# A change to a kernel

A Trainium2 kernel in raw Bass. Each change is traced through the code before it is run; then its result is given, and at the end why.

## The inputs

From the reference program:

~~~python
kernel_name = 'mk_flamingo_gated_d4_seqx_r4_b9c0dd'
~~~

The reference program's inputs, by name, type and shape:

~~~text
x: float32 [4, 1024, 256]
ctx_768: float32 [4, 77, 192]
mask_BxS2_bk0: bool [4, 77]
g_xattn: float32 [4]
g_ffn: float32 [4]
L0_xattn_ln_x_g: float32 [192]
L0_xattn_ln_x_b: float32 [192]
L0_xattn_ln_l_g: float32 [256]
L0_xattn_ln_l_b: float32 [256]
L0_xattn_qn_g: float32 [64]
L0_xattn_kn_g: float32 [64]
L0_xattn_Wq: float32 [256, 256]
L0_xattn_Wkv: float32 [512, 192]
L0_xattn_Wlkv: float32 [512, 256]
L0_xattn_Wo: float32 [256, 256]
L0_xattn_bo: float32 [256]
L0_ffn_router_w: float32 [256, 8]
L0_ffn_router_b: float32 [8]
L0_ffn_expert_w: float32 [8, 256, 256]
L0_ffn_expert_b: float32 [8, 256]
L1_xattn_Wq: float32 [256, 256]
L1_xattn_bq: float32 [256]
L1_xattn_Wk: float32 [192, 256]
L1_xattn_bk: float32 [256]
L1_xattn_Wv: float32 [192, 256]
L1_xattn_bv: float32 [256]
L1_xattn_Wo: float32 [256, 256]
L1_xattn_bo: float32 [256]
L1_ffn_gate_w: float32 [256, 8]
L1_ffn_w1: float32 [8, 256, 128]
L1_ffn_w2: float32 [8, 128, 256]
L1_ffn_w3: float32 [8, 256, 128]
L2_xattn_Wq: float32 [256, 1024]
L2_xattn_Wkv: float32 [192, 2048]
L2_xattn_Wproj: float32 [1024, 256]
L2_xattn_bproj: float32 [256]
L2_ffn_kernel: float32 [256, 256]
L2_ffn_bias: float32 [256]
L2_ffn_a: float32 [256, 16]
L2_ffn_b: float32 [16, 256]
L3_xattn_Wq: float32 [256, 256]
L3_xattn_bq: float32 [256]
L3_xattn_Wk: float32 [192, 256]
L3_xattn_bk: float32 [256]
L3_xattn_Wv: float32 [192, 256]
L3_xattn_bv: float32 [256]
L3_xattn_W1: float32 [256, 512]
L3_xattn_b1: float32 [512]
L3_xattn_W2: float32 [512, 256]
L3_xattn_b2: float32 [256]
L3_ffn_router_w: float32 [8, 256]
L3_ffn_w1: float32 [8, 256, 1024]
L3_ffn_b1: float32 [8, 1024]
L3_ffn_w2: float32 [8, 1024, 256]
L3_ffn_b2: float32 [8, 256]
~~~

## The kernel

This version passes the check below. Parts that the changes do not touch are left out, as marked.

~~~python
from contextlib import ExitStack, contextmanager
import concourse.bass as bass
from concourse import mybir
F32 = mybir.dt.float32
BF16 = mybir.dt.bfloat16
U8 = mybir.dt.uint8
U32 = mybir.dt.uint32
ALU = mybir.AluOpType
ACT = mybir.ActivationFunctionType
AX = mybir.AxisListType
P = 128
B, S, D = 4, 1024, 256
T = S // P
DK = D // P
BLK = 512
NB = S // BLK
TB = BLK // P
M = 77
# ... lines 19 to 21 left out
H0, DH0 = 4, 64
H1, DH1 = 16, 16
H2, DH2 = 16, 64
G = DK
HG = H1 // G
GM = HG * M
CH = [(c * P, min(P, GM - c * P)) for c in range((GM + P - 1) // P)]
# ... lines 29 to 44 left out
def flamingo_kernel(nc, a, out, upto=8):
    ctx = ExitStack()
    with ctx:
        named = []
        def sb(name, shape, dt=F32, stack=ctx):
            named.append(name)
            name = name if stack is ctx else f"{name}_{len(named)}"
            return stack.enter_context(nc.sbuf_tensor(name, shape, dt))
        def sem(name):
            return ctx.enter_context(nc.semaphore(name))
        psum = ctx.enter_context(nc.psum_tensor("psum", [P, 8 * 512], F32))
        def bank(i, n=512):
            return psum[:, 512 * i:512 * i + n]
# ... lines 58 to 64 left out
        def stage(name, count):
# ... lines 66 to 70 left out
                def _(sp):
                    sp.sem_clear(range(old[0].num, old[-1].num + 1))
# ... lines 73 to 76 left out
        ident = sb("ident", [P, P])
        ones_bf = sb("ones_bf", [1, P], BF16)
        ones_f = sb("ones_f", [P, P])
        upper = sb("upper", [P, P])
        cols = sb("cols", list(a["cols"].shape))
        rows = sb("rows", list(a["rows"].shape))
        tg = sb("tg", [P, 8])
        neg_half = sb("neg_half", [P, 16])
        rank = sb("rank", [P, T, E])
# ... lines 86 to 92 stand in the diff
        slot = sb("slot", [P, B * T], U32)
        prob = sb("prob", [P, B * T])
        taken = sb("taken", [P, E])
        x = sb("x", [P, T, D])
        xn = sb("xn", [P, T, D])
        xT = sb("xT", [P, DK, S])
        ctxT = sb("ctxT", [P, 2, M])
        cnT = sb("cnT", [P, 2, M])
        ctx_rep = sb("ctx_rep", [P, 2, GM])
        zeros = xn
        arena = ExitStack()
        ctx.enter_context(arena)
        def wsb(name, shape):
            return arena.enter_context(nc.sbuf_tensor(name, shape, F32))
        w0_qkv = wsb("w0_qkv", [P, DK, 3 * D])
        w0_ckv = wsb("w0_ckv", [P, 2, 2 * D])
# ... lines 109 to 131 left out
        def col(name, k=0):
            return cols[:, COLS[name] + k:COLS[name] + k + 1]
        def row(name):
            return rows[:, ROWS[name] * D:(ROWS[name] + 1) * D]
        def load(eng, group, *pairs):
            loads[group] = (sem("load_" + group), 16 * len(pairs))
            for dst, src in pairs:
                eng.dma_start(dst, src).then_inc(loads[group][0], 16)
        def loaded(eng, group):
            eng.wait_ge(*loads[group])
        def chunked(dst, src):
# ... lines 143 to 145 left out
            return [(dst[:, 0, :], src[0:P, :]), (dst[0:n - P, 1, :], src[P:n, :])]
        with stage("prepare", 9) as (block, (zeroed, selected, tanhed, maxed, absmax, scaled,
                                              rounded, gates, cleared)):
            quant_tmp = ExitStack()
# ... lines 150 to 152 left out
            def _(sp):
# ... lines 154 to 156 left out
                load(sp, "w0", *chunked(w0_qkv, a["w0_qkv"]), *chunked(w0_ckv, a["w0_ckv"]),
# ... lines 158 to 174 left out
                sp.wait_ge(cleared, 1)
# ... lines 176 to 180 left out
            def _(pool):
                n = [0]
                def fill(ap, value):
                    pool.memset(ap, value).then_inc(zeroed, 1)
                    n[0] += 1
                fill(ident[:, :], 0.0)
                fill(upper[:, :], 1.0)
# ... lines 188 to 194 stand in the diff
                fill(neg_half[:, :], -0.5)
                fill(taken[:, :], 0.0)
                fill(ctxT[:, :, :], 1.0)
                for e in range(E):
                    fill(rank[:, :, e:e + 1], float(E - e))
                pool.wait_ge(zeroed, n[0])
                def choose(ap, op, value, base, pattern, mult):
                    pool.affine_select(out=ap, in_=ap, compare_op=op, fill=value, base=base, pattern=pattern,
                                       channel_multiplier=mult).then_inc(selected, 1)
                choose(ident[:, :], ALU.not_equal, 1.0, 0, [[-1, P]], 1)
                choose(upper[:, :], ALU.is_ge, 0.0, 0, [[1, P]], -1)
                choose(head_of_feature[:, :], ALU.is_ge, 0.0, 0, [[-DH1, HG]], 1)
# ... lines 207 to 215 stand in the diff
                pool.partition_all_reduce(kscale[:, 1:2], kscale[:, 0:1], P,
                                          bass.bass_isa.ReduceOp.max).then_inc(absmax, 1)
            @block.scalar
            def _(act):
                loaded(act, "cols")
                act.activation(tg[:, :], cols[:, COLS["gates"]:COLS["gates"] + 8], ACT.Tanh).then_inc(tanhed, 1)
            @block.vector
            def _(dve):
                dve.memset(zeros[:, :, :], 0.0).then_inc(cleared, 1)
                loaded(dve, "rows")
                dve.wait_ge(tanhed, 1)
                for name, g in GATED:
                    dve.tensor_scalar(row(name), row(name), tg[:, g:g + 1], None, ALU.mult).then_inc(gates, 1)
                loaded(dve, "kern")
                dve.tensor_reduce(kscale[:, 0:1], kern[:, :, :], AX.XY, ALU.max,
                                  apply_absolute_value=True).then_inc(maxed, 1)
                dve.wait_ge(absmax, 1)
                dve.tensor_scalar(kscale[:, 2:3], kscale[:, 1:2], 1.0 / 7.0, None, ALU.mult).then_inc(scaled, 1)
                dve.wait_ge(scaled, 1)
                dve.reciprocal(kscale[:, 3:4], kscale[:, 2:3]).then_inc(scaled, 1)
                dve.wait_ge(scaled, 2)
                dve.tensor_scalar(wq8[:, :, :], kern[:, :, :], kscale[:, 3:4], None, ALU.mult).then_inc(scaled, 1)
# ... lines 238 to 245 left out
                dve.tensor_scalar(wq8[:, :, :], wq8[:, :, :], kscale[:, 2:3], None, ALU.mult).then_inc(rounded, 1)
            quant_tmp.close()
        def tiles_of(c):
            return range(c * TB, (c + 1) * TB)
        def tok(t):
            return slice(t * P, (t + 1) * P)
        def blk(c):
            return slice(c * BLK, (c + 1) * BLK)
        def norm_stage(name, bias_row=None, double=False):
            with stage(name, 10) as (block, (stated, varied, added, powed, normed, turned, evac,
                                             biased, s2, s3)), ExitStack() as tmp:
# ... lines 257 to 261 left out
                def _(dve):
                    for r in range(rounds):
                        src = x if r == 0 else xn
                        if r:
                            dve.wait_ge(normed, T * r)
                        for t in range(T):
                            dve.bn_stats(st[:, t, :], src[:, t, :]).then_inc(stated, 1)
# ... lines 269 to 271 left out
                        dve.wait_ge(powed, r + 1)
                        for t in range(T):
                            dve.tensor_scalar(xn[:, t, :], src[:, t, :], mv[:, t, 0:1], rs[:, 1, t:t + 1],
                                              ALU.subtract, ALU.mult).then_inc(normed, 1)
# ... lines 276 to 288 left out
                def _(pe):
                    for c in range(NB):
                        for t in tiles_of(c):
                            pe.wait_ge(normed, T * (rounds - 1) + t + 1)
                            for k in range(DK):
                                pe.transpose(bank(DK * c + k)[:, tok(t % TB)], xn[:, t, tok(k)],
                                             ident[:, :]).then_inc(turned, 1)
                @block.scalar
                def _(act):
                    for c in range(NB):
                        act.wait_ge(turned, DK * TB * (c + 1))
                        for k in range(DK):
                            if double:
                                act.activation(xT[:, k, blk(c)], bank(DK * c + k), ACT.Identity,
                                               bias=col("ln_l_b", k), scale=col("ln_l_g", k)).then_inc(evac, 1)
                            else:
                                act.activation(xT[:, k, blk(c)], bank(DK * c + k), ACT.Copy).then_inc(evac, 1)
        def project_stage(name, o_tok, w, group, chunks, gate, c0=0, count=T):
            with stage(name, 4) as (block, (turned, evac, summed, updated)), ExitStack() as tmp:
# ... lines 308 to 310 left out
                def _(pe):
                    loaded(pe, group)
                    def turn_tile(t):
                        if t >= 2:
                            pe.wait_ge(evac, per * (t - 1))
                        for k in range(chunks):
                            pe.transpose(bank(per * (t % 2) + k // 4)[:, tok(k % 4)], o_tok[:, t, tok(k)],
                                         ident[:, :]).then_inc(turned, 1)
# ... lines 319 to 341 left out
                def _(dve):
                    for t in range(count):
                        dve.wait_ge(summed, t + 1)
                        dve.scalar_tensor_tensor(out=x[:, c0 + t, :], in0=bank(6 + t % 2, D), scalar=tg[:, gate:gate + 1],
                                                 in1=x[:, c0 + t, :], op0=ALU.mult, op1=ALU.add).then_inc(updated, 1)
        def load_stage(b):
            with stage("load", 11) as (block, (xs, cs, ms, stated, added, powed, normed, masked, turned,
# ... lines 349 to 367 left out
                def _(dve):
# ... lines 369 to 372 left out
                    dve.wait_ge(powed, 1)
                    dve.tensor_scalar(c_nrm[:, :], c_tok[:, :], mv[:, 0:1], rs[:, 1:2], ALU.subtract,
                                      ALU.mult).then_inc(normed, 1)
                    dve.wait_ge(ms, 32)
                    dve.tensor_scalar(mask_col[:, :], col_u8[:, :], 1.0, LOW, ALU.subtract,
                                      ALU.mult).then_inc(masked, 1)
                    dve.tensor_scalar(mask_row[:, :], row_u8[:, :], 1.0, LOW, ALU.subtract,
                                      ALU.mult).then_inc(masked, 1)
                    dve.wait_ge(evac, 2)
                    dve.tensor_copy(ctx_rep[:, 0, :].rearrange("p (h m) -> p h m", m=M),
                                    ctxT[:, 0, :].unsqueeze(1).to_broadcast([P, HG, M])).then_inc(rep, 1)
                    dve.tensor_copy(ctx_rep[0:C1 + 1, 1, :].rearrange("p (h m) -> p h m", m=M),
                                    ctxT[0:C1 + 1, 1, :].unsqueeze(1).to_broadcast([C1 + 1, HG, M])
                                    ).then_inc(rep, 1)
                @block.gpsimd
                def _(pool):
                    pool.wait_ge(stated, 2)
                    pool.tensor_scalar(rs[:, 0:1], mv[:, 1:2], EPS, None, ALU.add).then_inc(added, 1)
                    pool.wait_ge(added, 1)
                    pool.tensor_tensor(rs[:, 1:2], rs[:, 0:1], neg_half[0:M, 0:1], ALU.pow).then_inc(powed, 1)
                @block.tensor
                def _(pe):
                    pe.wait_ge(cs, 16)
                    pe.transpose(bank(0, M), c_tok[:, 0:P], ident[0:M, 0:M])
                    pe.transpose(bank(1, M)[0:C1, :], c_tok[:, P:C], ident[0:M, 0:M]).then_inc(turned, 1)
                    pe.wait_ge(normed, 1)
                    pe.transpose(bank(2, M), c_nrm[:, 0:P], ident[0:M, 0:M])
                    pe.transpose(bank(3, M)[0:C1, :], c_nrm[:, P:C], ident[0:M, 0:M]).then_inc(turned, 1)
                @block.scalar
                def _(act):
                    act.wait_ge(turned, 1)
                    act.activation(ctxT[:, 0, :], bank(0, M), ACT.Copy).then_inc(evac, 1)
                    act.activation(ctxT[0:C1, 1, :], bank(1, M)[0:C1, :], ACT.Copy).then_inc(evac, 1)
                    act.wait_ge(turned, 2)
                    act.activation(cnT[:, 0, :], bank(2, M), ACT.Identity, bias=col("ln_x_b", 0),
                                   scale=col("ln_x_g", 0)).then_inc(evac, 1)
                    act.activation(cnT[0:C1, 1, :], bank(3, M)[0:C1, :], ACT.Identity,
                                   bias=col("ln_x_b", 1)[0:C1, :], scale=col("ln_x_g", 1)[0:C1, :]).then_inc(evac, 1)
        NK0 = T + 1
        KEYS0 = S + M
# ... lines 413 to 425 stand in the diff
                    def turn_tile(j):
                        n = key_rows(j)
                        pe.wait_ge(normed, j + 1)
                        if j >= 2:
                            pe.wait_ge(evac, 2 * (j - 1))
                        first = 0 if j < T else DK
                        for i in range(first, 2 * DK):
                            mm = pe.transpose(bank(4 + j % 2)[:, i * P:i * P + n], qk[0:n, j % 2, tok(i)],
# ... lines 434 to 447 stand in the diff
                                mm = pe.matmul(bank(2 + j % 2, D), xT[:, k, tok(j)], w0_qkv[:, k, 2 * D:3 * D],
                                               start=(k == 0), stop=(k == DK - 1))
# ... lines 450 to 495 stand in the diff
                        h = 0 if j < T else H0
# ... lines 497 to 511 stand in the diff
                        pool.wait_ge(summed, j + 1)
                        pool.tensor_scalar(fl[0:n, j, h:], ss[0:n, j, h:], 1.0 / DH0, 1e-16, ALU.mult,
                                           ALU.max).then_inc(floored, 1)
# ... lines 515 to 542 stand in the diff
                                           start=True, stop=(w == 512))
# ... lines 544 to 639 stand in the diff
            chain(dve.tensor_reduce(best, value, AX.X, ALU.max))
            chain(dve.tensor_tensor(onehot, value, over(best), ALU.is_equal))
            chain(dve.tensor_tensor(onehot, onehot, rank[:, :, :], ALU.mult))
            chain(dve.tensor_reduce(order, onehot, AX.X, ALU.max))
            chain(dve.tensor_tensor(onehot, onehot, over(order), ALU.is_equal))
        def over(v):
            return v.unsqueeze(2).to_broadcast([P, T, E])
# ... lines 647 to 654 left out
        def moe0_stage():
            with stage("moe0", 10) as (block, (logged, centred, exped, step, weighted, turned, wt_ready,
                                               mm_done, added, bias_done)), ExitStack() as tmp:
# ... lines 658 to 663 left out
                PAIRS = E // 2
                NBK = 5
                @block.tensor
                def _(pe):
                    loaded(pe, "e0")
                    for t in range(T):
                        for k in range(DK):
                            mm = pe.matmul(bank(6)[:, E * t:E * (t + 1)], xT[:, k, tok(t)], r0[:, k, :],
                                           start=(k == 0), stop=(k == DK - 1))
                    mm.then_inc(logged, 1)
                    for t in range(T):
                        for p in range(PAIRS):
# ... lines 676 to 678 left out
                            for k in range(DK):
                                mm = pe.matmul(bank(n % NBK), xT[:, k, tok(t)], e0[:, k, 512 * p:512 * (p + 1)],
                                               start=(k == 0), stop=(k == DK - 1))
                            mm.then_inc(mm_done, 1)
                        if t == 0:
# ... lines 684 to 687 left out
                            mm.then_inc(turned, 1)
# ... lines 689 to 695 left out
                def _(act):
                    act.wait_ge(centred, 1)
                    act.activation(ex[:, :, :], lg[:, :, :], ACT.Exp).then_inc(exped, 1)
                    act.wait_ge(turned, 1)
# ... lines 700 to 734 left out
        def moe1_stage():
            with stage("moe1", 12) as (block, (logged, centred, exped, step, weighted, up_done, silued, gated_h,
# ... lines 737 to 746 left out
                PAIRS = E // 2
                N = T * PAIRS
# ... lines 749 to 788 left out
                def _(act):
# ... lines 790 to 792 left out
                    def evacuate(n):
                        act.wait_ge(turned, n + 1)
                        if n >= 2:
                            act.wait_ge(down, n - 1)
                        act.activation(gT[:, n % 2, :, :], bank(3 + n % 2, D).rearrange("p (i q) -> p i q", q=P),
                                       ACT.Copy).then_inc(evac, 1)
                    for n in range(N + 2):
                        if n < N:
# ... lines 801 to 804 left out
                            for i in range(2):
                                e = 2 * p + i
                                act.activation(sl[:, n % 2, i, :], bank(n % 3)[:, i * D:i * D + P], ACT.Silu,
                                               scale=wt[:, t, e:e + 1]).then_inc(silued, 1)
# ... lines 809 to 849 left out
        def small_prepare_stage(name, group, wq, wk, wv, bq, qT, qTb, kbd, kbdb, vbig):
            with stage(name, 7) as (block, (q_done, q_evac, k_done, k_evac, v_done, v_evac, ones_done)), \
# ... lines 852 to 876 left out
                def _(act):
                    for i in range(G * NB):
                        g, c = divmod(i, NB)
                        act.wait_ge(q_done, i + 1)
                        act.activation(qT[:, g, blk(c)], bank(i % 2), ACT.Identity,
                                       bias=col(bq, g)).then_inc(q_evac, 1)
# ... lines 883 to 904 left out
                def _(pool):
                    for g in range(G):
                        pool.tensor_copy(vbig[:, :, g, DH1::DH1 + 1], head_of_row[:, :, :])
                    for i in range(G * NB):
                        g, c = divmod(i, NB)
                        pool.wait_ge(q_evac, i + 1)
                        pool.tensor_copy(qTb[:, g, blk(c)], qT[:, g, blk(c)])
        def small_shift_stage(name, qTb, kbdb, shift, clip):
            with stage(name, 5) as (block, (scored, maxed, capped, turned, shifted)), ExitStack() as tmp:
                mx = sb("mx", [P, T, H1], stack=tmp)
# ... lines 915 to 948 left out
                def _(act):
                    for c in range(NB):
                        act.wait_ge(turned, c + 1)
                        act.activation(shift[:, blk(c)], bank(6 + c)[0:H1, :], ACT.Copy,
                                       scale=-1.0).then_inc(shifted, 1)
        def small_attend_stage(name, qT, kbd, vbig, shift, o_tok):
            with stage(name, 5) as (block, (sdone, edone, pv, recd, ok)), ExitStack() as tmp:
                NPT = 4
                pt = sb("pt", [P, NPT, BLK], stack=tmp)
                rc = sb("rc", [P, 2, TB, HG], stack=tmp)
# ... lines 959 to 1022 left out
                pt = sb("pt", [P, NPT, BLK], stack=tmp)
                rc = sb("rc", [P, 2, TB, HG], stack=tmp)
# ... lines 1025 to 1122 left out
                def _(act):
                    act.wait_ge(k_done, 1)
                    for i in range(2):
                        act.activation(kT[:, 4 * i:4 * i + 4, :], bank(i, 4 * M).rearrange("p (j m) -> p j m", m=M),
                                       ACT.Copy).then_inc(k_evac, 1)
                @block.vector
                def _(dve):
                    dve.memset(v_aug[:, :, DH2:DH2 + 1], 1.0)
                    for i in range(2):
                        dve.wait_ge(v_done, i + 1)
                        dve.tensor_copy(v_aug[:, 8 * i:8 * i + 8, 0:DH2],
                                        bank(2 + i)[0:M, :].rearrange("p (h d) -> p h d", d=DH2)).then_inc(v_evac, 1)
                @block.gpsimd
                def _(pool):
                    pool.wait_ge(k_evac, 2)
                    pool.tensor_copy(kTb[:, :, :], kT[:, :, :])
        def attend2_stage(c, qT, qTb, kT, kTb, v_aug, o_tok):
            with stage("attend2", 12) as (block, (q_done, q_evac, q_bf, scored, maxed, turned, shifted, sdone,
                                                  edone, pv, recd, ok)), ExitStack() as tmp:
                mx = sb("mx", [P, TB, H2], stack=tmp)
                shift = sb("shift", [H2, BLK], BF16, stack=tmp)
                NPT = 2
                pt = sb("pt", [M, NPT, BLK], stack=tmp)
                rc = sb("rc", [P, 2, TB], stack=tmp)
                HB = 4
                def head(h):
                    return slice(DH2 * (h % 2), DH2 * (h % 2) + DH2), h // 2
# ... lines 1150 to 1152 left out
                def _(pe):
# ... lines 1154 to 1184 left out
                    def values(h):
# ... lines 1186 to 1198 left out
                def _(act):
# ... lines 1200 to 1202 left out
                    for h in range(H2):
# ... lines 1204 to 1206 left out
                        act.activation(pt[:, h % NPT, :], bank(6 + h % 2)[0:M, :], ACT.Exp,
                                       scale=float(DH2) ** -0.5).then_inc(edone, 1)
# ... lines 1209 to 1250 left out
                def _(act):
                    for c in range(NB):
                        act.wait_ge(a_done, c + 1)
                        act.activation(lowT[:, c, :], bank(c)[0:16, :], ACT.Copy).then_inc(a_evac, 1)
                @block.vector
                def _(dve):
                    for t in range(T):
                        dve.wait_ge(summed, t + 1)
                        dve.scalar_tensor_tensor(out=x[:, t, :], in0=bank(2 + t % 4, D), scalar=tg[:, 6:7],
                                                 in1=x[:, t, :], op0=ALU.mult, op1=ALU.add).then_inc(updated, 1)
# ... lines 1261 to 1306 left out
                def _(dve):
                    for t in range(T):
                        dve.wait_ge(summed, t + 1)
                        dve.scalar_tensor_tensor(out=x[:, t, :], in0=bank(6 + t % 2, D), scalar=tg[:, 3:4],
                                                 in1=x[:, t, :], op0=ALU.mult, op1=ALU.add).then_inc(updated, 1)
# ... lines 1312 to 1317 left out
                before = sb("before", [P, T + 1, E], stack=tmp)
                cum = sb("cum", [P, T, E], stack=tmp)
                s1 = sb("s1", [P, 8, T], stack=tmp)
                to = sb("to", [P, T], U32, stack=tmp)
                @block.sync
                def _(sp):
                    sp.dma_start(residual.rearrange("(b t p) d -> b p t d", p=P, t=T)[bass.ds(b, 1)]
                                 .rearrange("o p t d -> p (o t) d"), x[:, :, :]).then_inc(saved, 16)
                    sp.wait_ge(saved, 16)
# ... lines 1327 to 1339 left out
                def _(act):
                    act.wait_ge(centred, 1)
                    act.activation(ex[:, :, :], lg[:, :, :], ACT.Exp).then_inc(exped, 1)
# ... lines 1343 to 1380 left out
                def _(pool):
                    pool.wait_ge(placed, 1)
                    for t in range(T):
                        pool.indirect_dma_start(out=slots_in, out_offset=bass.IndirectOffsetOnAxis(
                            ap=to[:, t:t + 1], axis=0), in_=xn[:, t, :], in_offset=None,
                            bounds_check=SLOTS - 1, oob_is_err=False).then_inc(sent, 16)
                    pool.wait_ge(sent, b * (16 * T) + 16 * T)
        def expert_stage(e, bufs, mine, nxt):
            w1, w2, b1, b2, tk = bufs[mine]
            with stage("expert", 8) as (block, (loading, turned, evac, up_done, gelued, down, biased, stored)), \
# ... lines 1391 to 1435 left out
                def _(act):
                    for n in range(2 * FC):
                        half, f = divmod(n, FC)
                        act.wait_ge(up_done, n + 1)
                        act.activation(hT[:, f, half * HALF:(half + 1) * HALF], bank(4 + n % 2, HALF), ACT.Gelu,
                                       bias=b1[:, f:f + 1]).then_inc(gelued, 1)
                @block.vector
                def _(dve):
                    for i in range(2 * DK):
                        half, k = divmod(i, DK)
                        dve.wait_ge(turned, i + 1)
                        dve.tensor_copy(tT[:, k, half * HALF:(half + 1) * HALF], bank(i, HALF)).then_inc(evac, 1)
# ... lines 1448 to 1450 left out
        def expert_loads(sp, e, buf, loading):
# ... lines 1452 to 1459 left out
            sp.dma_start(b2[:, :], of(a["L3_ffn_b2"]).to_broadcast([P, D])).then_inc(loading, 16)
        def combine_stage(b):
            with stage("combine", 4) as (block, (xs, indexed, summed, stored)), ExitStack() as tmp:
# ... lines 1463 to 1467 left out
                def _(sp):
                    sp.dma_start(x[:, :, :], residual.rearrange(of_batch, p=P, t=T)[bass.ds(b, 1)]
                                 .rearrange("o p t d -> p (o t) d")).then_inc(xs, 16)
                    sp.wait_ge(summed, T)
# ... lines 1472 to 1475 left out
                def _(dve):
# ... lines 1477 to 1480 left out
                    for t in range(T):
                        dve.wait_ge(fetched[t], b * 16 + 16)
                        dve.scalar_tensor_tensor(out=x[:, t, :], in0=got[:, t, :], scalar=pr[:, t:t + 1],
                                                 in1=x[:, t, :], op0=ALU.mult, op1=ALU.add).then_inc(summed, 1)
                @block.gpsimd
                def _(pool):
                    pool.wait_ge(indexed, 1)
                    for t in range(T):
                        pool.indirect_dma_start(out=got[:, t, :], out_offset=None, in_=slots_out,
                                                in_offset=bass.IndirectOffsetOnAxis(ap=idx[:, t:t + 1], axis=0),
                                                bounds_check=SLOTS - 1, oob_is_err=True).then_inc(fetched[t], 16)
        def small_buffers(stack):
            return (sb("qT1", [P, G, S], stack=stack), sb("qTb1", [P, G, S], BF16, stack=stack),
                    sb("kbd", [P, G, GM], stack=stack), sb("kbdb", [P, G, GM], BF16, stack=stack),
                    sb("vbig", [P, len(CH), G, VW], stack=stack), sb("shift1", [H1, S], BF16, stack=stack))
        with nc.Fori(0, B) as b:
            at_start = turn[0]
            load_stage(b)
# ... lines 1499 to 1505 stand in the diff
                qkv0_stage(qT, kT, qTb, kTb, v_aug)
                attend0_stage(qT, kT, qTb, kTb, v_aug, xn)
            project_stage("project0", xn, w0_o, "w0", DK, 0)
            if upto > 1:
                norm_stage("norm1")
                moe0_stage()
            if upto > 2:
                norm_stage("norm2", bias_row="bo1")
                with ExitStack() as tmp:
# ... lines 1515 to 1522 left out
            if upto > 4:
                norm_stage("norm4", bias_row="bproj")
                with ExitStack() as tmp:
                    kT = sb("kT2", [P, KC2, M], stack=tmp)
                    kTb = sb("kTb2", [P, KC2, M], BF16, stack=tmp)
                    v_aug = sb("v2", [M, H2, DH2 + 1], stack=tmp)
                    qT = sb("qT2", [P, KC2, BLK], stack=tmp)
                    o_tok = sb("o2", [P, TB, H2 * DH2], stack=tmp)
                    kv2_stage(kT, kTb, v_aug)
                    for c in range(NB):
                        with ExitStack() as tmp2:
                            qTb = sb("qTb2", [P, KC2, BLK], BF16, stack=tmp2)
                            attend2_stage(c, qT, qTb, kT, kTb, v_aug, o_tok)
# ... lines 1536 to 1539 left out
            if upto > 6:
                norm_stage("norm6", bias_row="b2_3")
                with ExitStack() as tmp:
# ... lines 1543 to 1553 left out
                    def _(sp):
                        sp.dma_start(out.rearrange("(b t p) d -> b p t d", p=P, t=T)[bass.ds(b, 1)]
                                     .rearrange("o p t d -> p (o t) d"), x[:, :, :]).then_inc(dumped, 16)
                        sp.wait_ge(dumped, 16)
                        for group in loads:
                            loaded(sp, group)
# ... lines 1560 to 1570 left out
                    def _(sp):
                        expert_loads(sp, 0, bufs[0], loading)
                        sp.wait_ge(loading, 16 * 5)
# ... lines 1574 to 1623 left out
~~~

## The check

Each version is built for the chip and then run in the instruction-level simulator with its race detector on. The run must end, and the outputs must be finite and agree with the reference within bounds. A version can fail by a data race, a semaphore race, a deadlock, NaN or inf, wrong values, a read of memory that it has not written, or a refusal by the build. The simulator fills memory that was never written with NaN and refuses most reads of bytes that still belong to an earlier tile.

## Change 1, to the kernel above

~~~diff
--- before.py
+++ after.py
@@ -86,7 +86,6 @@
         head_of_feature = sb("head_of_feature", [P, HG])
         head_of_row = sb("head_of_row", [P, len(CH), HG])
         pick_row = sb("pick_row", [H1, G, GM], BF16)
-        pick0 = sb("pick0", [H0, H0, P], BF16)
         pick2 = sb("pick2", [H2, H2, M], BF16)
         mask_col = sb("mask_col", [M, 1])
         mask_row = sb("mask_row", [1, M], BF16)
@@ -188,7 +187,6 @@
                 fill(head_of_feature[:, :], 1.0)
                 fill(head_of_row[:, :, :], 1.0)
                 fill(pick_row[:, :, :], 0.0)
-                fill(pick0[:, :, :], 0.0)
                 fill(pick2[:, :, :], 0.0)
                 fill(ones_bf[:, :], 1.0)
                 fill(ones_f[:, :], 1.0)
@@ -207,9 +205,8 @@
                 choose(head_of_row[:, :, :], ALU.is_ge, 0.0, 0, [[P, len(CH)], [-M, HG]], 1)
                 choose(pick_row[:, :, :].rearrange("p g (h m) -> p g h m", m=M), ALU.not_equal, 1.0, 0,
                        [[-HG, G], [-1, HG], [0, M]], 1)
-                choose(pick0[:, :, :], ALU.not_equal, 1.0, 0, [[-1, H0], [0, P]], 1)
                 choose(pick2[:, :, :], ALU.not_equal, 1.0, 0, [[-1, H2], [0, M]], 1)
-                pool.wait_ge(selected, 7)
+                pool.wait_ge(selected, 6)
                 choose(head_of_feature[:, :], ALU.is_ge, 0.0, DH1 - 1, [[DH1, HG]], -1)
                 choose(head_of_row[:, :, :], ALU.is_ge, 0.0, M - 1, [[-P, len(CH)], [M, HG]], -1)
                 pool.wait_ge(maxed, 1)
@@ -413,13 +410,16 @@
         def key_rows(j):
             return P if j < T else M
         def qkv0_stage(qT, kT, qTb, kTb, v_aug):
-            with stage("qkv0", 10) as (block, (qk_done, v_done, squared, summed, floored, powed, normed, turned,
-                                               evac, v_evac)), ExitStack() as tmp:
+            with stage("qkv0", 11) as (block, (qk_done, v_done, squared, summed, floored, powed, normed, turned,
+                                               evac, v_evac, cleared)), ExitStack() as tmp:
                 sq = sb("sq", [P, 2, 2 * D], stack=tmp)
                 ss = sb("ss", [P, NK0, 2 * H0], stack=tmp)
                 fl = sb("fl", [P, NK0, 2 * H0], stack=tmp)
                 ri = sb("ri", [P, NK0, 2 * H0], stack=tmp)
                 qk = sb("qk", [P, 2, 2 * D], stack=tmp)
+                QB = 3
+                def qk_bank(j):
+                    return bank((0, 1, 6)[j % QB])
                 @block.tensor
                 def _(pe):
                     loaded(pe, "w0")
@@ -434,14 +434,14 @@
                                               ident[0:n, 0:n])
                         mm.then_inc(turned, 1)
                     for j in range(NK0):
-                        n = key_rows(j)
+                        if j >= QB:
+                            pe.wait_ge(normed, j - QB + 1)
+                            pe.wait_ge(squared, j - QB + 1)
                         if j >= 2:
-                            pe.wait_ge(normed, j - 1)
-                            pe.wait_ge(squared, j - 1)
                             pe.wait_ge(v_evac, j - 1)
                         if j < T:
                             for k in range(DK):
-                                mm = pe.matmul(bank(j % 2), xT[:, k, tok(j)], w0_qkv[:, k, 0:2 * D],
+                                mm = pe.matmul(qk_bank(j), xT[:, k, tok(j)], w0_qkv[:, k, 0:2 * D],
                                                start=(k == 0), stop=(k == DK - 1))
                             mm.then_inc(qk_done, 1)
                             for k in range(DK):
@@ -450,46 +450,66 @@
                             mm.then_inc(v_done, 1)
                         else:
                             for k, r in enumerate((P, C1)):
-                                mm = pe.matmul(bank(j % 2)[0:M, D:2 * D], cnT[0:r, k, :], w0_ckv[0:r, k, 0:D],
+                                mm = pe.matmul(qk_bank(j)[0:M, D:2 * D], cnT[0:r, k, :], w0_ckv[0:r, k, 0:D],
                                                start=(k == 0), stop=(k == 1))
                             mm.then_inc(qk_done, 1)
                             for k, r in enumerate((P, C1)):
                                 mm = pe.matmul(bank(2 + j % 2)[0:M, 0:D], cnT[0:r, k, :], w0_ckv[0:r, k, D:2 * D],
                                                start=(k == 0), stop=(k == 1))
                             mm.then_inc(v_done, 1)
-                        if j:
-                            turn_tile(j - 1)
+                        if j >= 2:
+                            turn_tile(j - 2)
+                    turn_tile(NK0 - 2)
                     turn_tile(NK0 - 1)
                 @block.scalar
                 def _(act):
                     def evacuate(j):
                         act.wait_ge(turned, j + 1)
                         n = key_rows(j)
-                        for i in range(2 * DK):
-                            src = bank(4 + j % 2)[:, i * P:i * P + n]
-                            if i < DK and j < T:
-                                act.activation(qT[:, i, tok(j)], src, ACT.Identity,
-                                               scale=col("qn_g"), bias=0.0)
-                            elif i >= DK:
-                                mm = act.activation(kT[:, i - DK, j * P:j * P + n], src, ACT.Identity,
-                                                    scale=col("kn_g"), bias=0.0)
-                                mm.then_inc(evac, 1)
+                        both = bank(4 + j % 2).rearrange("p (i q) -> p i q", q=P)[:, :, 0:n]
+                        if j < T:
+                            act.activation(qT[:, :, tok(j)], both[:, 0:DK, :], ACT.Identity,
+                                           scale=col("qn_g"), bias=0.0)
+                        for i in range(2):
+                            r = slice(DH0 * i, DH0 * (i + 1))
+                            op = act.activation(kT[r, i::2, j * P:j * P + n], both[r, DK:2 * DK, :], ACT.Identity,
+                                                scale=col("kn_g")[r, :], bias=0.0)
+                        op.then_inc(evac, 1)
                     for j in range(NK0):
                         n = key_rows(j)
                         lo = 0 if j < T else D
                         act.wait_ge(qk_done, j + 1)
                         if j >= 2:
                             act.wait_ge(summed, j - 1)
-                        act.activation(sq[0:n, j % 2, lo:], bank(j % 2)[0:n, lo:], ACT.Square).then_inc(squared, 1)
+                        act.activation(sq[0:n, j % 2, lo:], qk_bank(j)[0:n, lo:], ACT.Square).then_inc(squared, 1)
                         act.wait_ge(v_done, j + 1)
                         act.activation(v_aug[0:n, j, :, 0:DH0],
                                        bank(2 + j % 2, D)[0:n, :].rearrange("p (h d) -> p h d", d=DH0),
                                        ACT.Copy).then_inc(v_evac, 1)
-                        if j:
-                            evacuate(j - 1)
+                        if j >= 2:
+                            evacuate(j - 2)
+                    evacuate(NK0 - 2)
                     evacuate(NK0 - 1)
                 @block.vector
                 def _(dve):
+                    def scale_tile(j):
+                        n = key_rows(j)
+                        h = 0 if j < T else H0
+                        dve.wait_ge(powed, j + 1)
+                        if j >= 2:
+                            dve.wait_ge(turned, j - 1)
+                        dve.tensor_tensor(qk[0:n, j % 2, h * DH0:].rearrange("p (h d) -> p h d", d=DH0),
+                                          qk_bank(j)[0:n, h * DH0:].rearrange("p (h d) -> p h d", d=DH0),
+                                          ri[0:n, j, h:].unsqueeze(2).to_broadcast([n, 2 * H0 - h, DH0]),
+                                          ALU.mult).then_inc(normed, 1)
+                    def bf_tile(j):
+                        n = key_rows(j)
+                        dve.wait_ge(turned, j + 1)
+                        both = bank(4 + j % 2).rearrange("p (i q) -> p i q", q=P)[:, :, 0:n]
+                        if j < T:
+                            dve.tensor_scalar(qTb[:, :, tok(j)], both[:, 0:DK, :], col("qn_g"), None, ALU.mult)
+                        dve.tensor_scalar(kTb[:, :, j * P:j * P + n], both[:, DK:2 * DK, :], col("kn_g"), None,
+                                          ALU.mult).then_inc(evac, 1)
                     dve.memset(v_aug[:, :, :, DH0:DH0 + 1], 1.0)
                     for j in range(NK0):
                         n = key_rows(j)
@@ -497,15 +517,18 @@
                         dve.wait_ge(squared, j + 1)
                         dve.tensor_reduce(ss[0:n, j, h:], sq[0:n, j % 2, h * DH0:].rearrange("p (h d) -> p h d", d=DH0),
                                           AX.X, ALU.add).then_inc(summed, 1)
-                        dve.wait_ge(powed, j + 1)
-                        if j >= 2:
-                            dve.wait_ge(turned, j - 1)
-                        dve.tensor_tensor(qk[0:n, j % 2, h * DH0:].rearrange("p (h d) -> p h d", d=DH0),
-                                          bank(j % 2)[0:n, h * DH0:].rearrange("p (h d) -> p h d", d=DH0),
-                                          ri[0:n, j, h:].unsqueeze(2).to_broadcast([n, 2 * H0 - h, DH0]),
-                                          ALU.mult).then_inc(normed, 1)
+                        if j:
+                            scale_tile(j - 1)
+                        if j >= 3:
+                            bf_tile(j - 3)
+                    scale_tile(NK0 - 1)
+                    for j in range(NK0 - 3, NK0):
+                        bf_tile(j)
                 @block.gpsimd
                 def _(pool):
+                    for i in range(2):
+                        pool.memset(kT[DH0 * (1 - i):DH0 * (2 - i), i::2, :], 0.0).then_inc(cleared, 1)
+                    pool.wait_ge(cleared, 2)
                     for j in range(NK0):
                         n = key_rows(j)
                         h = 0 if j < T else H0
@@ -515,28 +538,28 @@
                         pool.wait_ge(floored, j + 1)
                         pool.tensor_tensor(ri[0:n, j, h:], fl[0:n, j, h:], neg_half[0:n, h:2 * H0],
                                            ALU.pow).then_inc(powed, 1)
-                    pool.wait_ge(evac, 2 * NK0)
-                    for k in range(DK):
-                        pool.tensor_copy(qTb[:, k, :], qT[:, k, :])
-                        pool.tensor_copy(kTb[:, k, 0:KEYS0], kT[:, k, 0:KEYS0])
         def attend0_stage(qT, kT, qTb, kTb, v_aug, o_tok):
             with stage("attend0", 9) as (block, (scored, maxed, turned, shifted, sdone, edone, pv, ok,
                                                  recd)), ExitStack() as tmp:
-                mx = sb("mx", [P, T, H0], stack=tmp)
-                shift = sb("shift", [H0, NB, BLK], BF16, stack=tmp)
+                mx = sb("mx", [P, 2, TB], stack=tmp)
+                shift = sb("shift", [1, 2, BLK], BF16, stack=tmp)
                 NPT = 4
                 pt = sb("pt", [P, NPT, BLK], stack=tmp)
                 rc = sb("rc", [P, 2, TB], stack=tmp)
-                def head(h):
-                    return slice(DH0 * (h % 2), DH0 * (h % 2) + DH0), h // 2
-                N = H0 * NK0
+                UNITS = H0 * NB
+                R = NK0 + 1
+                def unit(u):
+                    return divmod(u, NB)
+                def ring(u, j):
+                    return bank(3 + (u * R + j + 1) % 3)
                 @block.tensor
                 def _(pe):
-                    def score_max(t, h):
-                        r, k = head(h)
-                        n = H0 * t + h
-                        if n:
-                            pe.wait_ge(maxed, n)
+                    def score_max(u, q):
+                        h, c = unit(u)
+                        t = c * TB + q
+                        r, k = slice(DH0 * (h % 2), DH0 * (h % 2 + 1)), h // 2
+                        if u * TB + q:
+                            pe.wait_ge(maxed, u * TB + q)
                         for lo in range(0, KEYS0, 512):
                             w = min(512, KEYS0 - lo)
                             mm = pe.matmul(psum[:, lo:lo + w], qTb[r, k, tok(t)], kTb[r, k, lo:lo + w],
@@ -544,96 +567,91 @@
                         mm = pe.matmul(psum[:, S:S + M], ones_bf[0:1, :], mask_row[0:1, :],
                                        start=False, stop=True)
                         mm.then_inc(scored, 1)
-                    def turn_max(c):
-                        pe.wait_ge(maxed, H0 * TB * (c + 1))
-                        for t in tiles_of(c):
-                            mm = pe.transpose(bank(3, BLK)[0:H0, tok(t % TB)], mx[:, t, :], ident[:, :])
+                    def bank_free(u, j):
+                        turn_ = u * R + j + 1 - 3
+                        if turn_ < 0:
+                            return
+                        v, i = divmod(turn_, R)
+                        if i == 0:
+                            pe.wait_ge(shifted, v + 1)
+                        else:
+                            pe.wait_ge(edone, v * NK0 + i)
+                    def turn_max(u):
+                        pe.wait_ge(maxed, TB * (u + 1))
+                        bank_free(u, -1)
+                        for q in range(TB):
+                            mm = pe.transpose(ring(u, -1)[0:1, tok(q)], mx[:, u % 2, q:q + 1], ident[:, :])
                         mm.then_inc(turned, 1)
-                    def scores(c, i):
-                        h, j = divmod(i, NK0)
-                        r, k = head(h)
-                        n = c * N + i
+                    def scores(u, j):
+                        h, c = unit(u)
                         w = key_rows(j)
-                        if i == 0:
-                            pe.wait_ge(shifted, c + 1)
-                        if n >= 3:
-                            pe.wait_ge(edone, n - 2)
-                        pe.matmul(bank(3 + n % 3)[0:w, :], kT[r, k, j * P:j * P + w], qT[r, k, blk(c)],
+                        if j == 0:
+                            pe.wait_ge(shifted, u + 1)
+                        bank_free(u, j)
+                        pe.matmul(ring(u, j)[0:w, :], kT[:, h, j * P:j * P + w], qT[:, h // 2, blk(c)],
                                   start=True, stop=False)
-                        pe.matmul(bank(3 + n % 3)[0:w, :], pick0[:, h, 0:w], shift[:, c, :],
+                        pe.matmul(ring(u, j)[0:w, :], ones_bf[0:1, 0:w], shift[:, u % 2, :],
                                   start=False, stop=True).then_inc(sdone, 1)
-                    def values(c, i):
-                        h, j = divmod(i, NK0)
-                        n = c * N + i
+                    def values(u, j):
+                        h = unit(u)[0]
+                        n = u * NK0 + j
                         w = key_rows(j)
                         pe.wait_ge(edone, n + 1)
-                        g = c * H0 + h
-                        if j == 0 and g >= 2:
-                            pe.wait_ge(ok, g - 1)
+                        if j == 0 and u >= 2:
+                            pe.wait_ge(ok, u - 1)
                         for q in range(TB):
-                            mm = pe.matmul(bank(6 + g % 2)[:, q * (DH0 + 1):(q + 1) * (DH0 + 1)],
+                            mm = pe.matmul(bank(6 + u % 2)[:, q * (DH0 + 1):(q + 1) * (DH0 + 1)],
                                            pt[0:w, n % NPT, tok(q)], v_aug[0:w, j, h, :],
                                            start=(j == 0 and q == 0), stop=(j == NK0 - 1), skip_group_check=True)
                         mm.then_inc(pv, 1)
-                    for t in tiles_of(0):
-                        for h in range(H0):
-                            score_max(t, h)
+                    for q in range(TB):
+                        score_max(0, q)
                     turn_max(0)
-                    ahead = [(t, h) for t in tiles_of(1) for h in range(H0)]
-                    for c in range(NB):
-                        for i in range(N + 2):
-                            if i < N:
-                                scores(c, i)
-                            if i >= 2:
-                                values(c, i - 2)
-                            if c == 0 and i % 2 == 0 and ahead:
-                                score_max(*ahead.pop(0))
-                        if c == 0:
-                            pe.wait_ge(edone, N)
-                            turn_max(1)
+                    for n in range(UNITS * NK0 + 2):
+                        u, j = divmod(n, NK0)
+                        if u < UNITS:
+                            scores(u, j)
+                        if n >= 2:
+                            values(*divmod(n - 2, NK0))
+                        if u + 1 < UNITS and j % 2 == 1:
+                            score_max(u + 1, j // 2)
+                        if u + 1 < UNITS and j == NK0 - 1:
+                            turn_max(u + 1)
                 @block.scalar
                 def _(act):
-                    for c in range(NB):
-                        for i in range(N):
-                            h, j = divmod(i, NK0)
-                            n = c * N + i
-                            w = key_rows(j)
-                            act.wait_ge(sdone, n + 1)
-                            if n >= NPT:
-                                act.wait_ge(pv, n - NPT + 1)
-                            act.activation(pt[0:w, n % NPT, :], bank(3 + n % 3)[0:w, :], ACT.Exp,
-                                           scale=float(DH0) ** -0.5,
-                                           bias=(mask_col[:, 0:1] if j == T else 0.0)).then_inc(edone, 1)
-                @block.vector
-                def _(dve):
-                    def largest(t, h):
-                        dve.wait_ge(scored, H0 * t + h + 1)
-                        dve.tensor_reduce(mx[:, t, h:h + 1], psum[:, 0:KEYS0], AX.X, ALU.max).then_inc(maxed, 1)
-                    def shift_rows(c):
-                        dve.wait_ge(turned, c + 1)
-                        dve.tensor_scalar(shift[:, c, :], bank(3)[0:H0, :], -1.0, None, ALU.mult).then_inc(shifted, 1)
-                    def outputs(c, h):
-                        g = c * H0 + h
-                        dve.wait_ge(pv, NK0 * (g + 1))
-                        o = bank(6 + g % 2, TB * (DH0 + 1)).rearrange("p (q d) -> p q d", d=DH0 + 1)
-                        dve.reciprocal(rc[:, g % 2, :].unsqueeze(2), o[:, :, DH0:DH0 + 1]).then_inc(recd, 1)
-                        dve.wait_ge(recd, g + 1)
+                    for n in range(UNITS * NK0):
+                        u, j = divmod(n, NK0)
+                        w = key_rows(j)
+                        act.wait_ge(sdone, n + 1)
+                        if n >= NPT:
+                            act.wait_ge(pv, n - NPT + 1)
+                        act.activation(pt[0:w, n % NPT, :], ring(u, j)[0:w, :], ACT.Exp,
+                                       scale=float(DH0) ** -0.5,
+                                       bias=(mask_col[:, 0:1] if j == T else 0.0)).then_inc(edone, 1)
+                @block.vector
+                def _(dve):
+                    def find_shift(u):
+                        for q in range(TB):
+                            dve.wait_ge(scored, u * TB + q + 1)
+                            dve.tensor_reduce(mx[:, u % 2, q:q + 1], psum[:, 0:KEYS0], AX.X,
+                                              ALU.max).then_inc(maxed, 1)
+                        dve.wait_ge(turned, u + 1)
+                        dve.tensor_scalar(shift[:, u % 2, :], ring(u, -1)[0:1, :], -1.0, None,
+                                          ALU.mult).then_inc(shifted, 1)
+                    def outputs(u):
+                        h, c = unit(u)
+                        dve.wait_ge(pv, NK0 * (u + 1))
+                        o = bank(6 + u % 2, TB * (DH0 + 1)).rearrange("p (q d) -> p q d", d=DH0 + 1)
+                        dve.reciprocal(rc[:, u % 2, :].unsqueeze(2), o[:, :, DH0:DH0 + 1]).then_inc(recd, 1)
+                        dve.wait_ge(recd, u + 1)
                         dve.tensor_tensor(o_tok[:, c * TB:(c + 1) * TB, h * DH0:(h + 1) * DH0], o[:, :, 0:DH0],
-                                          rc[:, g % 2, :].unsqueeze(2).to_broadcast([P, TB, DH0]),
+                                          rc[:, u % 2, :].unsqueeze(2).to_broadcast([P, TB, DH0]),
                                           ALU.mult).then_inc(ok, 1)
-                    for t in tiles_of(0):
-                        for h in range(H0):
-                            largest(t, h)
-                    shift_rows(0)
-                    ahead = [(t, h) for t in tiles_of(1) for h in range(H0)]
-                    for h in range(H0):
-                        for _ in range(5 if ahead else 0):
-                            if ahead:
-                                largest(*ahead.pop(0))
-                        outputs(0, h)
-                    shift_rows(1)
-                    for h in range(H0):
-                        outputs(1, h)
+                    find_shift(0)
+                    for u in range(UNITS):
+                        if u + 1 < UNITS:
+                            find_shift(u + 1)
+                        outputs(u)
         def first_largest(chain, dve, value, onehot, best, order):
             def over(v):
                 return v.unsqueeze(2).to_broadcast([P, T, E])
@@ -1499,7 +1517,7 @@
             norm_stage("norm0", bias_row="bo0", double=True)
             with ExitStack() as tmp:
                 qT = sb("qT0", [P, DK, S], stack=tmp)
-                kT = sb("kT0", [P, DK, KEYS0 + 3], stack=tmp)
+                kT = sb("kT0", [P, H0, KEYS0 + 3], stack=tmp)
                 qTb = sb("qTb0", [P, DK, S], BF16, stack=tmp)
                 kTb = sb("kTb0", [P, DK, KEYS0 + 3], BF16, stack=tmp)
                 v_aug = sb("v0", [P, NK0, H0, DH0 + 1], stack=tmp)
~~~

### Trace

1. The diff in order.
 - `pick0`, its fill and its choose are removed; the `selected` wait goes from 7 to 6.
 - `qkv0` gains an eleventh semaphore, `cleared`. The qk product rotates over banks 0, 1, 6. `turn_tile` runs two tiles late.
 - ScalarE `evacuate` writes `qT` and a per-head `kT`, with one `evac` increment per tile.
 - VectorE gains `scale_tile` and `bf_tile`; the latter also increments `evac`. Banks 4 and 5 are read by both engines.
 - Pool clears halves of `kT` and loses its final bf16 copies.
 - `attend0` becomes eight units with a ring of banks 3, 4, 5. `mx` is [P,2,4] and `shift` is [1,2,512].
 - `kT0` becomes [P, 4, 1104].

2. Prepare. The chooses before the wait are now ident, upper, head_of_feature, head_of_row, pick_row, pick2: six, matching `pool.wait_ge(selected, 6)`. The fill count is `n[0]`, which adjusts itself. The printed scores now use `ones_bf` instead of `pick0`. Closed.

3. qk banks. Tile 3 reuses bank 0 of tile 0. It waits `normed` 1 and `squared` 1, the two readers of tile 0. Tile 8 reuses bank (0,1,6)[2]=6 of tile 5, waiting for 6 and 6, again tile 5. Banks 2 and 3 wait `v_evac >= j-1`, which is tile j-2. Bank 6 is used by nothing else in this stage. Closed.

4. Progress in qkv0. VectorE order is reduce(0), reduce(1), scale(0), reduce(2), scale(1), reduce(3), scale(2), bf(0), and so on. PE at j=3 needs `normed` 1, reached after reduce(1), which needs only tiles 0 and 1. PE at j=4 runs `turn_tile(2)`, needing `normed` 3: scale(2) follows reduce(3), and tile 3 is already issued. bf(0) needs `turned` 1, given by `turn_tile(0)` in PE trip j=2. At the end, turns 7 and 8 need scale(7) and scale(8), then bf(6), bf(7), bf(8) drain. No cycle.

5. The `evac` count. PE holds `if j >= 2: pe.wait_ge(evac, 2 * (j - 1))` before transposing tile j into `bank(4 + j % 2)`. Before the change both increments of a tile came from ScalarE, in order, so the count named tiles exactly. Now one comes from `op.then_inc(evac, 1)` on ScalarE and one from `ALU.mult).then_inc(evac, 1)` in `bf_tile` on VectorE. Does a count of 2(j-1) still mean both engines finished tiles 0..j-2?

6. First case, `turn_tile(2)`, waiting `evac >= 2` before overwriting bank 4, which holds tile 0. By then `turned` can be 2. ScalarE evacuates tile 0 in its trip 2 and tile 1 in its trip 3. Trip 3 needs `qk_done` 4, `summed` 2 and `v_done` 4, then `turned` 2. PE issues tile 3's products and `turn_tile(1)` in trip 3, before `turn_tile(2)` in trip 4. So ScalarE can supply both increments while `bf_tile(0)` has not run. The intended pair is one from each engine. Different increments can meet the wait.

7. Does another wait close it? `turn_tile(2)` also waits `normed >= 3`, that is `scale_tile(2)`. VectorE trip 3 issues reduce(3), scale(2), and only then bf(0). So `normed` 3 comes before the `bf_tile(0)` read of bank 4 and does not cover it. ScalarE's `summed` and `squared` waits concern the reduction only. PE's `v_evac` is ScalarE's. No printed wait orders bf(0) before `turn_tile(2)`.

8. A middle trip, `turn_tile(5)`: wait is 8, wanted 4 from each engine. ScalarE may have finished tiles 0..4 (5 increments). `normed` 6 guarantees only bf(0), bf(1) and bf(2) on VectorE (3 increments). 5+3=8 meets the wait while bf(3) may still be reading bank 5, which tile 5 is about to overwrite. The last, `turn_tile(8)`: wait 14, met by 8 from ScalarE and 6 from VectorE, with bf(6) outstanding on bank 4. The hole recurs at every trip. PE writing a bank that VectorE reads is also the collision that the Trainium skill's PSUM page describes.

9. The `kT` clears. Pool clears partitions 64-127 of heads 0, 2 and 0-63 of heads 1, 3. ScalarE writes the opposite halves: i=0 rows 0-63 into `0::2`, i=1 rows 64-127 into `1::2`. These are disjoint. The [r, 2, n] shapes of source and destination agree. `attend0` reads all 128 partitions of head h, with the other half zero, so contracting against `qT[:, h // 2]` gives the head's score. Closed.

10. bf16 copies. `bf_tile` writes `qTb` for j<8 and `kTb` up to column 1100, matching `KEYS0`. For j=8 it reads only chunks DK..2DK-1, which `first = DK` transposed. Closed.

11. The attend0 ring. Index is 10u+j+1, with `turn_max` at j=-1. PE order is scores(u,8), then turn_max(u+1), consistent with the indices. `bank_free(1,-1)` looks at index 7, scores(0,6), and waits `edone` 7, correct. `bank_free(1,2)` looks at index 10, `turn_max(1)`, and waits `shifted` 2, correct. Score maxima run at j=1,3,5,7, four per unit, matching `TB`.

12. attend0 reuse. `mx[u%2]` is rewritten by find_shift(u+2), after the `turned` wait in find_shift(u). `shift[u%2]` is rewritten after turn_max(u+2), which PE issues after unit u's scores; matmuls complete in program order by the Trainium skill's TensorE page. values(2,0) waits `ok` 1 from outputs(0), which needs only `pv` 9. No cycle.

13. Space: `kT0` grows by 2*1104*4 = 8832 bytes per partition, and `pick0` returns 1024. The total cannot be formed, since lines are left out.

14. Weighing. The fault is the shared `evac`: its wait can be met by two ScalarE increments in place of one from each engine, first at `turn_tile(2)`. The bank 4 overwrite under `bf_tile(0)` follows from that wait, so the semaphore race is met before the data race. The build's space is only an unformed sum. The forecast is a semaphore race on `evac` in qkv0, with a data race on banks 4 and 5 as the nearest alternative.

Verdict before the run: it fails with a semaphore race (chance of passing: 7 in 100).

### Result

The version failed with a semaphore race.

~~~text
SemaphoreRace: PE (I-476) waits for semaphore $148 stage_1_8 >= 2, which can be met by DVE (I-642) (incremented it to 2) and also by Activation (I-569) (incremented it to 3): on hardware the wait may pass after either.
~~~

## Trying a fix

Steps 5 and 6 found it: `stage_1_8` is `evac`, the PE wait for 2 is the one in `turn_tile(2)`, and the DVE and Activation increments reach 2 and 3. If `bf_tile` keeps its PSUM read and its increment, and the order between the two engines' increments is left as it is, a repair must count it apart from `evacuate` and wait for j-1 of each.

~~~diff
--- before.py
+++ after.py
@@ -411,6 +411,6 @@
             return P if j < T else M
         def qkv0_stage(qT, kT, qTb, kTb, v_aug):
-            with stage("qkv0", 11) as (block, (qk_done, v_done, squared, summed, floored, powed, normed, turned,
-                                               evac, v_evac, cleared)), ExitStack() as tmp:
+            with stage("qkv0", 12) as (block, (qk_done, v_done, squared, summed, floored, powed, normed, turned,
+                                               evac, v_evac, cleared, bf_done)), ExitStack() as tmp:
                 sq = sb("sq", [P, 2, 2 * D], stack=tmp)
                 ss = sb("ss", [P, NK0, 2 * H0], stack=tmp)
@@ -428,5 +428,6 @@
                         pe.wait_ge(normed, j + 1)
                         if j >= 2:
-                            pe.wait_ge(evac, 2 * (j - 1))
+                            pe.wait_ge(evac, j - 1)
+                            pe.wait_ge(bf_done, j - 1)
                         first = 0 if j < T else DK
                         for i in range(first, 2 * DK):
@@ -510,5 +511,5 @@
                             dve.tensor_scalar(qTb[:, :, tok(j)], both[:, 0:DK, :], col("qn_g"), None, ALU.mult)
                         dve.tensor_scalar(kTb[:, :, j * P:j * P + n], both[:, DK:2 * DK, :], col("kn_g"), None,
-                                          ALU.mult).then_inc(evac, 1)
+                                          ALU.mult).then_inc(bf_done, 1)
                     dve.memset(v_aug[:, :, :, DH0:DH0 + 1], 1.0)
                     for j in range(NK0):
~~~

Each semaphore now has one incrementing engine, so j-1 on both names tiles 0 to j-2 and covers both readers of the bank. `bf_tile(j-2)` runs in VectorE trip j+1, before PE needs it in trip j+2, so no cycle appears. Twelve semaphores match `moe1` and `attend2`. Concurrent reads of banks 4 and 5 by two engines stay as the change made them. A fault in `attend0` may have been hidden, but a pass is likelier. Chance of passing: 85 in 100.

The patched version failed with a data race.

~~~text
PsumBankConflict: PSUM bank conflict (core 0): DVE READ(psum) and the earlier Activation READ(psum) both use PSUM bank 4, partitions 0-31, and nothing orders them: the earlier instruction is Activation instruction #47 and engine DVE is only synchronized with Activation instructions through #44. Two engines may not access one 2048-byte PSUM bank within the same 32-partition quadrant at the same time, reads included and whether or not their bytes overlap (here partitions 0-63 on Activation and 0-127 on DVE): the bank is one single-ported RAM per partition and the hardware does not arbitrate. On trn2 the NEFF runs to completion and NRT reports TRAINIUM_NC_ERROR_TYPE_PSUM_COLLISION (NRT_EXEC_COMPLETED_WITH_ERR, code 1004), a colliding read can return corrupted data and a colliding Activation or DVE write is mostly dropped; measured for every pairing of a PE write, an Activation read or write and a DVE read or write in one block, clean across quadrants and across banks. Order the two with a semaphore wait, or put them on different banks. (neuron-cc's scheduler fences such pairs, in a pass
~~~

### A second try, on top of the first

The semaphore race is gone; the bank conflict it hid now shows, and the first patch left those reads unordered. DVE reads PSUM bank 4 while an earlier Activation read, #47, is ordered only through #44; the message is cut at its end. In `bank(4 + j % 2)`, `evacuate(j)` and `bf_tile(j)` both read tile j; inside each the only wait is for `turned` at j+1, and for the last three tiles nothing else orders the two reads. The Activation read on partitions 0-63 has the shape of the `kT` write with `i` = 0, and the DVE read on 0-127 that of `bf_tile`. The change set this off by moving the bf16 copies from Pool's SBUF reads to PSUM. One engine has to wait for the other: `bf_tile(j)` can wait for `evac` at j+1, which follows the last Activation read. VectorE already runs that tile later, and bank 5 is mended by the same line.

~~~diff
--- before.py
+++ after.py
@@ -506,5 +506,5 @@
                     def bf_tile(j):
                         n = key_rows(j)
-                        dve.wait_ge(turned, j + 1)
+                        dve.wait_ge(evac, j + 1)
                         both = bank(4 + j % 2).rearrange("p (i q) -> p i q", q=P)[:, :, 0:n]
                         if j < T:
~~~

ScalarE alone increments `evac`, after `turned`, so the new wait orders all three engines on banks 4 and 5. In VectorE trip j, `bf_tile(j - 3)` needs `evacuate(j - 3)` from ScalarE trip j-1, which needs nothing of that VectorE trip; the last three tiles drain likewise, so no cycle appears. Banks 0, 1 and 6 are ordered by `squared`, `summed`, `powed` and, for PE's reuse, `normed`, and the ring in `attend0` by `shifted` and `edone`. A fault in a left-out part remains possible. Chance of passing: 88 in 100.

The patched version passed the check.

The run confirms that separate counts and the wait on `evac` in `bf_tile` together pass; the patched version was not run on a chip. The fault is cured: what the last wait takes away is the forbidden overlap of two reads of one bank. The PE wait on `evac` is now implied by `bf_done`, so the first try's "must" is too strict in asking for a wait for j-1 of each. The second try's "One engine has to wait for the other" is too strict as well, since the message also allows different banks. No other printed place needs mending. The first try's "in VectorE trip j+1, before PE needs it in trip j+2" fails at the end: `turn_tile(7)` and `turn_tile(8)` follow PE's loop, and `bf_tile(6)` follows VectorE's.

## Why change 1 failed

Where every increment is +1, as here, an increment that a wait for a count did not count is safe only when it is ordered after the wait or after the increments counted. An `evacuate(1)` ahead of `bf_tile(0)` is ordered after neither. In the earlier kernel ScalarE supplied both increments in order.

The second rule comes from the second message: two engines may not access one PSUM bank in one quadrant at the same time, reads included. Before the change only ScalarE read banks 4 and 5, and Pool made the bf16 copies from SBUF after the last `evac`.

A chip could go wrong too (not run): PE could overwrite bank 4 under VectorE's read. The Trainium skill's PSUM page says that such a meeting raises `PSUM_COLLISION` and gives wrong data, and says the same of ScalarE and VectorE reading one bank and quadrant together.

The trace in hindsight. The forecast was right. Steps 5 to 7 decided it, and the counts in step 8 recompute correctly. Step 7 is false where it gives ScalarE a `squared` wait: ScalarE increments `squared`, and PE and VectorE wait for it; the step's conclusion stands. Step 12 is false in "needs only `pv` 9": `outputs(0)` also sits behind `find_shift(1)`, which waits `scored` 5 to 8 and `turned` 2, and then waits `recd` 1; PE issues those products before `values(2,0)`, so no cycle forms. Step 1 says that both engines read banks 4 and 5, but no step names their unordered reads as a hazard, and the run after the first patch failed on them. The nearest alternative, a data race on banks 4 and 5, was foreseen as PE's overwrite; the one that showed was between two reads. The patched version has neither. Step 13 left space unformed; the failing version built.

To carry over. When a second engine takes over some increments of a semaphore, check whether either engine can run ahead and supply the other's missing counts, and whether the two engines may now access the same PSUM bank and quadrant together, reads included.
